# A change to a kernel

A Trainium2 kernel in raw Bass. Each change is traced through the code before it is run; then its result is given, and at the end why.

## The inputs

From the reference program:

~~~python
kernel_name = 'mk_prb_d1_jaxref_r8_f8fe02'
_drawn_inputs = setup_inputs
def setup_inputs(seed: int=0):
    np.random.seed(seed)
    _w = jnp.asarray
    def _L0_attn_setup():
        import jax, jax.numpy as jnp
        import numpy as np
        B, N, D = (2, 1024, 128)
        H = 16
        HD = D // H
        EPS = 1e-06
        def _feature_map(a):
            return jax.nn.elu(a) + 1.0
        key = jax.random.key(seed)
        ks = jax.random.split(key, 5)
        scale = 1.0 / np.sqrt(D)
        return {'x': jax.random.normal(ks[0], (B, N, D), dtype=jnp.float32), 'Wq': jax.random.normal(ks[1], (D, D), dtype=jnp.float32) * scale, 'Wk': jax.random.normal(ks[2], (D, D), dtype=jnp.float32) * scale, 'Wv': jax.random.normal(ks[3], (D, D), dtype=jnp.float32) * scale, 'Wo': jax.random.normal(ks[4], (D, D), dtype=jnp.float32) * scale}
    _L0_attn_in = _L0_attn_setup()
    def _L0_ffn_setup():
        import jax, jax.numpy as jnp
        import numpy as np
        E, D, F = (8, 128, 512)
        B, S = (4, 256)
        def _layernorm(x, g, b, eps=1e-05):
            mu = jnp.mean(x, axis=-1, keepdims=True)
            var = jnp.var(x, axis=-1, keepdims=True)
            return (x - mu) * jax.lax.rsqrt(var + eps) * g + b
        key = jax.random.key(seed)
        ks = jax.random.split(key, 5)
        return {'input_features': jax.random.normal(ks[0], (B, S, D), jnp.float32), 'centroids': jax.random.normal(ks[1], (E, D), jnp.float32) * 0.1, 'ln_g': jnp.ones((E, D), jnp.float32), 'ln_b': jnp.zeros((E, D), jnp.float32), 'w1': jax.random.normal(ks[2], (E, F, D), jnp.float32) * (1.0 / np.sqrt(D).astype(np.float32)), 'b1': jnp.zeros((E, F), jnp.float32), 'w2': jax.random.normal(ks[3], (E, D, F), jnp.float32) * (1.0 / np.sqrt(F).astype(np.float32)), 'b2': jnp.zeros((E, D), jnp.float32)}
    _L0_ffn_in = _L0_ffn_setup()
    _d = {'L0_attn_x': _L0_attn_in['x'], 'L0_attn_Wq': _L0_attn_in['Wq'], 'L0_attn_Wk': _L0_attn_in['Wk'], 'L0_attn_Wv': _L0_attn_in['Wv'], 'L0_attn_Wo': _L0_attn_in['Wo'], 'L0_ffn_centroids': _L0_ffn_in['centroids'], 'L0_ffn_ln_g': _L0_ffn_in['ln_g'], 'L0_ffn_ln_b': _L0_ffn_in['ln_b'], 'L0_ffn_w1': _L0_ffn_in['w1'], 'L0_ffn_b1': _L0_ffn_in['b1'], 'L0_ffn_w2': _L0_ffn_in['w2'], 'L0_ffn_b2': _L0_ffn_in['b2']}
    _x0 = _d['L0_attn_x']
    _d['L0_attn_x'] = jax.random.normal(jax.random.fold_in(jax.random.key(seed), 1), (16, 256, 128), dtype=_x0.dtype)
    del _x0
    return _d
def setup_inputs(seed=0):
    import zlib
    import numpy as np
    out = dict(_drawn_inputs(seed))
    spreads = {'L0_ffn_ln_g': (1.0, 0.2),
     'L0_ffn_ln_b': (0.0, 0.276),
     'L0_ffn_b1': (0.0, 0.284),
     'L0_ffn_b2': (0.0, 0.1)}
    factors = {'L0_attn_Wq': 7.135, 'L0_attn_Wk': 3.773}
    for name, (base, spread) in spreads.items():
        noise = np.random.default_rng([zlib.crc32(name.encode()), seed]).standard_normal(out[name].shape)
        drawn = base * np.exp(spread * noise) if base else spread * noise
        out[name] = jnp.asarray(drawn.astype(out[name].dtype))
    for name, factor in factors.items():
        out[name] = (out[name] * factor).astype(out[name].dtype)
    return out
~~~

## The kernel

This version passes the check below. Parts that the changes do not touch are left out, as marked.

~~~python
import concourse.bass as bass
from concourse import mybir
from contextlib import ExitStack
def linear_attention_and_routed_experts(
    nc, x_dram, wq_dram, wk_dram, wv_dram, wo_dram, cent_dram, g_dram, b_dram, w1_dram, b1_dram, w2_dram, b2_dram, out_dram,
):
    f32, bf16, i32 = mybir.dt.float32, mybir.dt.bfloat16, mybir.dt.int32
    ALU = mybir.AluOpType
    ACT = mybir.ActivationFunctionType
    AX = mybir.AxisListType
    P = 128
    NB, NS, D = x_dram.shape
    NTOK = NB * NS
    NT = NTOK // P
    TB = NS // P
    _, FC, E = b1_dram.shape
    F = FC * P
    H = 16
    HD = D // H
# ... lines 20 to 26 stand in the diff
    X_FIRST = 4
    TG = 4
# ... lines 29 to 56 stand in the diff
            return ctx.enter_context(nc.sbuf_tensor(name, shape, dt))
# ... lines 58 to 67 stand in the diff
        b1 = sb("b1", [P, FC, E])
        b2 = sb("b2", [P, E * D])
        ident = sb("ident", [P, P])
        head_mask = sb("head_mask", [P, KVW])
# ... lines 72 to 84 stand in the diff
        z = sb("z", [P, NT, ZW])
        base = sb("base", [P, NT, D])
        xnT = sb("xnT", [P, NT * P])
        stats = sb("stats", [P, 2, TC, 6])
        ms_a, ms_b = sb("ms_a", [P, 3, TC]), sb("ms_b", [P, 2, TC])
        mean = sb("mean", [P, NT])
# ... lines 91 to 94 left out
        rstd = sb("rstd", [P, NCH, 2, TC])
# ... lines 96 to 101 left out
        first = sb("first", [P, NT])
        chosen = sb("chosen", [P, E, NT], bf16)
        upto = sb("upto", [P, E * NT + 1])
# ... lines 105 to 122 stand in the diff
        q_neg, q_exp = k_neg, k_exp
        feat_q = sb("feat_q", [P, 2, TB * P])
# ... lines 125 to 127 left out
        rows = z
# ... lines 129 to 132 left out
        weight = sb("weight", [P, 2, 1])
        y_own = sb("y_own", [P, 2, D])
# ... lines 135 to 141 stand in the diff
        y_in = [sem(f"y_in{c}") for c in range(PIECES)]
        summed = sem("summed")
# ... lines 144 to 160 stand in the diff
        ht_done, ht_copied, att_done, base_ready = (sem(n) for n in ("ht_done", "ht_copied", "att_done", "base_ready"))
        turn_done, rowsT_ready, zt_ready, h_done, h_ready, y_done, y_own_ready, weight_ready, y_ready = (
            sem(n) for n in ("turn_done", "rowsT_ready", "zt_ready", "h_done", "h_ready", "y_done", "y_own_ready", "weight_ready", "y_ready"))
        block = ctx.enter_context(nc.Block())
        def wait_for(eng, s, n):
# ... lines 166 to 175 stand in the diff
            def __init__(self, eng):
                self.eng, self.loaded = eng, {}
# ... lines 178 to 182 left out
            def expert(self, s):
                v, at = self.word(s)
                return (v >> at) & 7 if at else v & 7
            def tile(self, s):
                v, at = self.word(s)
# ... lines 188 to 200 stand in the diff
            sp.dma_start(b1[:, :, :], b1_dram).then_inc(bias_in, 16)
# ... lines 202 to 210 stand in the diff
                sp.dma_start(w1_now[:, s % W1_RING, :], w1_dram[:, bass.ds(e * F, F)]).then_inc(w1_in[s % W1_RING], 16)
            sp.wait_ge(expert_ready, 1)
# ... lines 213 to 215 left out
            sp.wait_ge(y_out, 16 * NT)
            for c in range(PIECES):
                part = slice(c * TP, (c + 1) * TP)
                sp.dma_start(y_back[:, part, 0:D], y_t[:, part, :]).then_inc(y_in[c], 16)
# ... lines 220 to 231 stand in the diff
            pool.wait_ge(const_step, 3)
            g.affine_select(out=ident[:, :], in_=ident[:, :], compare_op=ALU.not_equal, fill=1.0, base=0,
                            pattern=[[-1, P]], channel_multiplier=1).then_inc(ident_ready, 1)
# ... lines 235 to 240 left out
            for col, shape in ((head_mask[:, 0:D], [0, HD]), (head_mask[:, D:KVW], [0, 1])):
                v = col.rearrange("p (h j) -> p h j", h=H)
                g.affine_select(out=v, in_=v, compare_op=ALU.is_ge, fill=0.0, base=HD - 1,
                                pattern=[[HD, H], shape], channel_multiplier=-1).then_inc(const_ready, 1)
            g.affine_select(out=before[:, :], in_=before[:, :], compare_op=ALU.is_ge, fill=0.0, base=-1,
                            pattern=[[1, P]], channel_multiplier=-1).then_inc(const_ready, 1)
            g.iota(rank_e[:, :, :], pattern=[[-1, E], [0, NT]], base=E, channel_multiplier=0, **fine).then_inc(const_ready, 1)
# ... lines 248 to 264 stand in the diff
                    out=rows[:, t, :], out_offset=None, in_=z_dram,
                    in_offset=bass.IndirectOffsetOnAxis(ap=token_at[:, t:t + 1], axis=0),
                ).then_inc(gather_in[t % AHEAD], 16)
            def scatter(t):
                pool.wait_ge(y_ready, min(t + E, NSTEP))
                g.indirect_dma_start(
                    out=y_dram, out_offset=bass.IndirectOffsetOnAxis(ap=token_at[:, t:t + 1], axis=0),
                    in_=y_rows[:, t, :], in_offset=None,
# ... lines 273 to 283 stand in the diff
            a = nc.scalar
            def sqrt_of(c):
                act.wait_ge(var_ready, c + 1)
                a.activation(std[:, c, :, :], var_e[:, c, :, :], ACT.Sqrt).then_inc(std_ready, 1)
            def copy_xnT(gr):
                act.wait_ge(xt_done, gr + 1)
                a.activation(xnT[:, gr * TG * P:(gr + 1) * TG * P], bank[gr % 2][:, :], ACT.Copy).then_inc(xnT_ready, 1)
# ... lines 291 to 294 left out
            def normalise(gr):
                act.wait_ge(rstd_ready, gr * TG // TC + 1)
# ... lines 297 to 334 stand in the diff
                exp_of_k(b, b % 2)
            def exp_of_q(b, par):
                act.wait_ge(q_done, b + 1)
                wait_for(act, q_ready, b - 1)
                a.activation(q_neg[:, par, :], bank[Q][:, 0:TB * P], ACT.Relu, scale=-1.0).then_inc(q_neg_ready, 1)
                act.wait_ge(q_neg_ready, b + 1)
                a.activation(q_exp[:, par, :], q_neg[:, par, :], ACT.Exp, scale=-1.0).then_inc(q_exp_ready, 1)
            def copy_headsT(b, par):
                act.wait_ge(ht_done, b + 1)
                a.activation(headsT[:, par, :], bank[HT][:, 0:TB * P], ACT.Copy).then_inc(ht_copied, 1)
            def hidden(s, par, e):
                act.wait_ge(h_done, s + 1)
                for c in range(FC):
                    last = a.activation(hT[:, par, c * P:(c + 1) * P], bank[2 + par][:, c * P:(c + 1) * P], ACT.Relu,
                                        bias=b1[:, c, bass.ds(e, 1)])
                last.then_inc(h_ready, 1)
# ... lines 351 to 357 stand in the diff
            steps = Steps(act)
            copy_rowsT(0)
            copy_rowsT(1)
            for s in range(NSTEP):
                if (b := batch(s, 0)) is not None:
                    exp_of_q(b, b % 2)
                if s + 2 < NT:
                    copy_rowsT(s + 2)
# ... lines 366 to 371 stand in the diff
            pe.wait_ge(ident_ready, 1)
            def transpose_x(gr):
                pe.wait_ge(xn_by_dve, gr + 1)
                pe.wait_ge(xn_by_act, gr + 1)
                wait_for(pe, xnT_ready, gr - 1)
# ... lines 377 to 405 stand in the diff
                t_.matmul(bank[RANKS][:, E * NT:2 * E * NT], ones[:, :], hot, start=True, stop=True).then_inc(ranks_done, 1)
            def tokens():
                pe.wait_ge(tile_val_ready, 2)
                for t in range(NT):
                    if t % TH == 0:
                        pe.wait_ge(lane_ready, t // TH + 1)
                    last = t_.matmul(bank[TOKENS][:, 0:2 * NT], lane_hot[:, :, t], tile_val[:, :, :, t].rearrange("p a s -> p (a s)"),
# ... lines 413 to 445 stand in the diff
                t_.matmul(bank[Q][:, 0:TB * P], wq[:, :], xnT[:, b * (TB * P):(b + 1) * (TB * P)], start=True, stop=True)\
# ... lines 447 to 452 stand in the diff
                                   start=True, stop=True)
                mm.then_inc(num_done, 1)
            def turn_heads(b, par):
                pe.wait_ge(heads_ready, b + 1)
                wait_for(pe, ht_copied, b)
                for j in range(TB):
                    mm = t_.transpose(bank[HT][:, j * P:(j + 1) * P], heads[:, par, j, :], ident[:, :])
                mm.then_inc(ht_done, 1)
            def out_project(b, par):
                pe.wait_ge(ht_copied, b + 1)
                wait_for(pe, base_ready, b)
                for j in range(TB):
                    mm = t_.matmul(bank[OUT][:, j * D:(j + 1) * D], headsT[:, par, j * P:(j + 1) * P], wo[:, :],
                                   start=True, stop=True)
                mm.then_inc(att_done, 1)
# ... lines 468 to 471 left out
            def hidden(s, par):
                pe.wait_ge(zt_ready, s + 1)
                pe.wait_ge(w1_in[s % W1_RING], 16 * (s // W1_RING + 1))
                for c in range(FC):
                    last = t_.matmul(bank[2 + par][:, c * P:(c + 1) * P], w1_now[:, s % W1_RING, c * P:(c + 1) * P], zT[:, par, :],
                                     start=True, stop=True)
                last.then_inc(h_done, 1)
            def second(s, par, e):
                pe.wait_ge(h_ready, s + 1)
                wait_for(pe, y_own_ready, s if y_bank(s) == y_bank(s - 1) else s - 1)
                for c in range(FC):
# ... lines 483 to 489 stand in the diff
            steps = Steps(pe)
            turn_rows(0)
            turn_rows(1)
            for s in range(NSTEP + 1):
# ... lines 494 to 502 left out
                    second(s - 1, (s - 1) % 2, steps.expert(s - 1))
                if (b := batch(s, 2)) is not None:
# ... lines 505 to 510 stand in the diff
            def statistics(c):
                if c < NCH:
                    dve.wait_ge(x_in[c] if c else x_first_in, 16)
                    for j in range(TC):
                        if c == 0 and j == X_FIRST:
                            dve.wait_ge(x_in[c], 16)
# ... lines 517 to 557 left out
                        yield
# ... lines 559 to 564 stand in the diff
            for c in range(NCH):
# ... lines 566 to 572 left out
            def sum_rows(c):
                part = slice(c * TC, (c + 1) * TC)
                dve.wait_ge(xn_by_act, (c + 1) * TC // TG)
                dve.wait_ge(xn_by_dve, (c + 1) * TC // TG)
                v_.tensor_tensor(base[:, part, :], x[:, part, :], xn[:, part, :], ALU.add).then_inc(sum_ready, 1)
            steps_done = [0]
            def then(ins):
                steps_done[0] += 1
                ins.then_inc(route, 1)
                dve.wait_ge(route, steps_done[0])
            ahead = upto[:, 0:E * NT].rearrange("p (e t) -> p e t", e=E)
# ... lines 584 to 591 stand in the diff
                    dve.wait_ge(const_ready, 4)
                then(v_.tensor_tensor(rt_a[:, :, part], aff.rearrange("p t e -> p e t"),
                                      aff_max[:, part].unsqueeze(1).to_broadcast([P, E, TC]), ALU.is_equal))
                then(v_.tensor_tensor(rt_b[:, :, part], rt_a[:, :, part], rank_e[:, :, part], ALU.mult))
                then(v_.tensor_reduce(first[:, part], rt_b[:, :, part].rearrange("p e t -> p t e"), AX.X, ALU.max))
                last = v_.tensor_tensor(chosen[:, :, part], rank_e[:, :, part], first[:, part].unsqueeze(1).to_broadcast([P, E, TC]), ALU.is_equal)
# ... lines 598 to 607 stand in the diff
                then(v_.tensor_tensor_scan(upto[:, 1:], ones_f[:, :], total_p, 0.0, ALU.mult, ALU.add))
                then(v_.tensor_tensor(rt_b[:, :, :], ahead, rank_p, ALU.add))
                then(v_.tensor_tensor(rt_a[:, :, :], rt_b[:, :, :], chosen[:, :, :], ALU.mult))
                then(v_.tensor_reduce(pos[:, :], rt_a[:, :, :].rearrange("p e t -> p t e"), AX.X, ALU.add))
                then(v_.tensor_scalar(pos_up[:, :], pos[:, :], -(P - 1) / 2.0, TO_TILES, ALU.add, ALU.add))
# ... lines 613 to 653 stand in the diff
            sum_rows(3)
            def features_k(b):
                dve.wait_ge(sum_ready, b * TB // TC + 1)
# ... lines 657 to 671 stand in the diff
                v_.scalar_tensor_tensor(feat_q[:, par, :], bank[Q][:, 0:TB * P], 0.0, q_exp[:, par, :], ALU.max, ALU.add)\
                  .then_inc(q_ready, 1)
            def divide(b, par, between):
                dve.wait_ge(num_done, b + 1)
                nd = bank[NUM][:, 0:TB * KVW].rearrange("p (j c) -> p j c", j=TB)
                v_.tensor_scalar(den[:, :, :], nd[:, :, D:KVW], EPS_ATT, None, ALU.add).then_inc(den_ready, 1)
# ... lines 678 to 685 left out
            def add_attention(b):
                dve.wait_ge(att_done, b + 1)
                dve.wait_ge(sum_ready, NCH)
                two = base[:, b * TB:(b + 1) * TB, :]
                v_.tensor_tensor(two, bank[OUT][:, 0:TB * D].rearrange("p (j d) -> p j d", j=TB), two, ALU.add).then_inc(base_ready, 1)
            def turned(s, par, e, tile):
                dve.wait_ge(rowsT_ready, min(s + 1, NT))
                wait_for(dve, h_done, s - 1)
                v_.tensor_scalar(zT[:, par, :], one(rowsT, tile), ln_g[:, bass.ds(e, 1)], ln_b[:, bass.ds(e, 1)],
# ... lines 695 to 703 stand in the diff
                dve.wait_ge(y_own_ready, s + 1)
                wait_for(dve, y_ready, s)
                v_.scalar_tensor_tensor(one(y_rows, tile), y_own[:, par, :], weight[:, par, :], one(y_rows, tile), ALU.mult, ALU.add)\
                  .then_inc(y_ready, 1)
# ... lines 708 to 713 stand in the diff
                if s >= 2:
# ... lines 715 to 722 left out
                add = (lambda: add_attention(done)) if done is not None else (lambda: None)
                if b is not None:
# ... lines 725 to 730 stand in the diff
                dve.wait_ge(base_ready, NB)
                v_.tensor_tensor(base[:, part, :], base[:, part, :], y_back[:, part, 0:D], ALU.add).then_inc(summed, 1)
def kernel(L0_attn_x, L0_attn_Wq, L0_attn_Wk, L0_attn_Wv, L0_attn_Wo, L0_ffn_centroids, L0_ffn_ln_g, L0_ffn_ln_b,
# ... lines 734 to 737 left out
    P = 128
    x = np.ascontiguousarray(L0_attn_x)
    w1, b1, w2 = (np.asarray(v) for v in (L0_ffn_w1, L0_ffn_b1, L0_ffn_w2))
    E, F, D = w1.shape
# ... lines 742 to 762 left out
~~~

## The check

Each version is built for the chip and then run in the instruction-level simulator with its race detector on. The run must end, and the outputs must be finite and agree with the reference within bounds. A version can fail by a data race, a semaphore race, a deadlock, NaN or inf, wrong values, a read of memory that it has not written, or a refusal by the build. The simulator fills memory that was never written with NaN and refuses most reads of bytes that still belong to an earlier tile. The race detector takes semaphore waits and drains, with what follows from them, as order. Queue order serves between TensorE's matmuls and transposes, except in the row-tile case below; on another engine it does not order a compute instruction's write after an earlier compute instruction's read, whatever the distance. It also counts as data races, when nothing orders them, two engines on one PSUM bank and 32-partition quadrant, reads included; two matmuls from different row tiles of one tiling mode into one bank and quadrant; and two Pool instructions in which different Q7 cores both read or both write the same 16 partitions, the cores being counted from each operand's start partition. A wait on an engine's compute instruction covers its earlier compute instructions. Most reads of SBUF or PSUM bytes last written under another tensor's name are refused, padding included.

## Change 1, to the kernel above

~~~diff
--- before.py
+++ after.py
@@ -20,7 +20,7 @@
     KVW = D + H
     NSTEP = NT + E - 1
     ZW = D + 4
-    Z_ALPHA, Z_RANK = D, D + 1
+    Z_ALPHA = D
     EPS_LN, EPS_ATT = 1e-5, 1e-6
     NCH = 4
     TC = NT // NCH
@@ -29,28 +29,31 @@
     XN_ACT = 1
     NG = NT // TG
     LAG = 1
-    V_BANKS = 2
-    V_EARLY, V_MID = 2, 12
+    V_BANKS = 3
+    Z_DVE = 2
+    Z_LATE = 1
+    K_EARLY = 6
+    KV_PER_BANK = 3
     KV_BANKS = 2
     KV_LAG = 3
     AHEAD = 4
     W1_RING = 4
-    HALVES = 2
-    TH = NT // HALVES
+    PARTS = 4
+    TH = NT // PARTS
     PER_WORD = 3
-    SPAN = 2
-    BEHIND = 14
+    IN_STEPS = 14
+    Q_AHEAD = 7
     PIECES = 8
     TP = NT // PIECES
     TO_TILES = 1.5 * P * 2.0 ** 23
     WORDS = NSTEP // PER_WORD
     assert D == P and TB == 2 and NSTEP == WORDS * PER_WORD and 8 * NT <= 256 and E == 8
-    x_t = x_dram.rearrange("b (j p) d -> p (b j) d", p=P)
-    out_t = out_dram.rearrange("b (j p) d -> p (b j) d", p=P)
+    x_t = x_dram.rearrange("b (p j) d -> p b j d", p=P)
+    out_t = out_dram.rearrange("b (p j) d -> p b j d", p=P)
     z_dram = nc.dram_tensor("z_rows", (NTOK, ZW), f32, kind="Internal").ap()
     y_dram = nc.dram_tensor("y_rows_out", (NTOK, D), f32, kind="Internal").ap()
-    y_t = y_dram.rearrange("(t p) d -> p t d", p=P)
-    z_t = z_dram.rearrange("(t p) d -> p t d", p=P)
+    y_t = y_dram.rearrange("(p t) d -> p t d", p=P)
+    z_t = z_dram.rearrange("(p t) d -> p t d", p=P)
     ctx = ExitStack()
     with ctx:
         def sb(name, shape, dt=f32):
@@ -58,10 +61,10 @@
         def sem(name):
             return ctx.enter_context(nc.semaphore(name))
         bank = [ctx.enter_context(nc.psum_tensor(f"bank{i}", [P, 512], f32)) for i in range(8)]
-        AFF, RANKS, TOKENS = (4, 5, 6, 7), 4, 5
+        RANKS, TOKENS, KV_EARLY, KV_LATE = 7, 4, 5, 2
         ZT, Q, NUM, HT, OUT = 0, 1, 4, 5, 7
-        wq, wk, wv, wo = (sb(n, [P, D]) for n in ("wq", "wk", "wv", "wo"))
-        cent = sb("cent", [P, E])
+        wq, wk, wo = (sb(n, [P, D]) for n in ("wq", "wk", "wo"))
+        cent_wv = sb("cent_wv", [P, E + D])
         ln_g, ln_b = sb("ln_g", [P, E]), sb("ln_b", [P, E])
         w1_now = sb("w1_now", [P, W1_RING, F])
         w2 = sb("w2", [P, E * FC * D])
@@ -72,13 +75,16 @@
         before = sb("before", [P, P], bf16)
         ones = sb("ones", [P, P], bf16)
         lane_neg = sb("lane_neg", [P, P, NT], bf16)
+        lane_row = sb("lane_row", [P, P], bf16)
         tile_start = sb("tile_start", [P, NT, NT], bf16)
+        start_row = sb("start_row", [P, NT], bf16)
         tile_no = sb("tile_no", [P, NT], bf16)
         part_no = sb("part_no", [P, 1])
         rank_e = sb("rank_e", [P, E, NT])
         ones_f = sb("ones_f", [P, E * NT])
         reach = sb("reach", [P, NSTEP, E - 1])
         step_8 = sb("step_8", [1, NSTEP])
+        step_pos = sb("step_pos", [P, NSTEP])
         place_in_word = sb("place_in_word", [1, PER_WORD])
         x = sb("x", [P, NT, D])
         xn = sb("xn", [P, NT, D])
@@ -105,18 +111,18 @@
         pos = sb("pos", [P, NT])
         pos_up = sb("pos_up", [P, NT])
         lo_neg, hi = sb("lo_neg", [P, NT], bf16), sb("hi", [P, NT], bf16)
-        lane_hot = sb("lane_hot", [P, P, NT], bf16)
+        lane_hot = lane_neg
         tile_hot = sb("tile_hot", [P, NT, NT], bf16)
         tile_val = sb("tile_val", [P, 2, NT, NT], bf16)
         tok_c = sb("tok_c", [P, 2, NT])
         token_at = sb("token_at", [P, NT], i32)
         starts = sb("starts", [P, E - 1])
         past = sb("past", [P, NSTEP, E - 1])
-        ex_f, ex_rank = sb("ex_f", [P, NSTEP]), sb("ex_rank", [P, NSTEP])
+        ex_f, row_pos, row_ex, own = (sb(n, [P, NSTEP]) for n in ("ex_f", "row_pos", "row_ex", "own"))
         code = sb("code", [1, NSTEP])
         code_p = sb("code_p", [1, NSTEP])
         word_f, word = sb("word_f", [1, WORDS]), sb("word", [1, WORDS], i32)
-        v_all = sb("v_all", [P, NT, KVW])
+        v_all = sb("v_all", [P, NT, E + KVW])
         feat_k = x
         kv_all = sb("kv_all", [P, NB, KVW])
         k_neg, k_exp = (sb(n, [P, 2, TB * P]) for n in ("k_neg", "k_exp"))
@@ -135,7 +141,7 @@
         y_rows = sb("y_rows", [P, NT, D])
         x_first_in = sem("x_first_in")
         x_in = [sem(f"x_in{c}") for c in range(NCH)]
-        cent_in, small_in, bias_in, attw_in, w2_in = (sem(n) for n in ("cent_in", "small_in", "bias_in", "attw_in", "w2_in"))
+        cent_wv_in, small_in, bias_in, attw_in, w2_in = (sem(n) for n in ("cent_wv_in", "small_in", "bias_in", "attw_in", "w2_in"))
         w1_in = [sem(f"w1_in{i}") for i in range(W1_RING)]
         z_out = sem("z_out")
         gather_in = [sem(f"gather_in{i}") for i in range(AHEAD)]
@@ -144,17 +150,20 @@
         out_done = sem("out_done")
         y_out = sem("y_out")
         const_step, const_ready, ident_ready = sem("const_step"), sem("const_ready"), sem("ident_ready")
-        aug_ready, y_zeroed = sem("aug_ready"), sem("y_zeroed")
+        aug_ready, y_zeroed, rows_ready, lane_full, starts_full = (
+            sem(n) for n in ("aug_ready", "y_zeroed", "rows_ready", "lane_full", "starts_full"))
         stat_done, chain, var_ready, std_ready = sem("stat_done"), sem("chain"), sem("var_ready"), sem("std_ready")
         xn_by_dve, xn_by_act, z_ready, rstd_ready = sem("xn_by_dve"), sem("xn_by_act"), sem("z_ready"), sem("rstd_ready")
-        xt_done, xnT_ready, aff_done = sem("xt_done"), sem("xnT_ready"), sem("aff_done")
+        z_by_dve = sem("z_by_dve")
+        xt_done, xnT_ready = sem("xt_done"), sem("xnT_ready")
         route, max_ready, sig_exp, chosen_ready, meta_ready = (
             sem(n) for n in ("route", "max_ready", "sig_exp", "chosen_ready", "meta_ready"))
         ranks_done, tok_done, index_ready, expert_ready = (sem(n) for n in ("ranks_done", "tok_done", "index_ready", "expert_ready"))
-        rank_read, lane_ready, tile_val_ready = sem("rank_read"), sem("lane_ready"), sem("tile_val_ready")
+        lane_ready, tile_val_ready, own_ready = sem("lane_ready"), sem("tile_val_ready"), sem("own_ready")
         v_done, v_copied = sem("v_done"), sem("v_copied")
         k_done, k_neg_ready, k_exp_ready, k_ready, kv_done, kv_ready = (
             sem(n) for n in ("k_done", "k_neg_ready", "k_exp_ready", "k_ready", "kv_done", "kv_ready"))
+        kv_early = sem("kv_early")
         sum_ready = sem("sum_ready")
         q_done, q_neg_ready, q_exp_ready, q_ready = (sem(n) for n in ("q_done", "q_neg_ready", "q_exp_ready", "q_ready"))
         num_done, den_ready, rden_ready, heads_ready = (sem(n) for n in ("num_done", "den_ready", "rden_ready", "heads_ready"))
@@ -166,10 +175,9 @@
             if n > 0:
                 eng.wait_ge(s, n)
         def y_bank(s):
-            return 6 if s < SPAN * NB + 2 else 6 + s % 2
+            return 6 if s < IN_STEPS + 4 else 6 + s % 2
         def batch(s, stage):
-            b, at = divmod(s - stage, SPAN)
-            return b if at == 0 and 0 <= b < NB else None
+            return s - stage if 0 <= s - stage < IN_STEPS else None
         def one(v, i):
             return v[:, bass.ds(i, 1), 0:D].rearrange("p a d -> p (a d)")
         class Steps:
@@ -188,13 +196,16 @@
                 return (v >> (at + 3)) & 31
         @block.sync
         def _(sp):
-            sp.dma_start(x[:, 0:X_FIRST, :], x_t[:, 0:X_FIRST, :]).then_inc(x_first_in, 16)
+            def load_x(first_t, last_t):
+                pairs = slice(first_t // TB, last_t // TB)
+                return sp.dma_start(x[:, first_t:last_t, :].rearrange("p (b j) d -> p b j d", j=TB), x_t[:, pairs, :, :])
+            load_x(0, X_FIRST).then_inc(x_first_in, 16)
             for c in range(NCH):
-                first_t = X_FIRST if c == 0 else c * TC
-                sp.dma_start(x[:, first_t:(c + 1) * TC, :], x_t[:, first_t:(c + 1) * TC, :]).then_inc(x_in[c], 16)
+                load_x(X_FIRST if c == 0 else c * TC, (c + 1) * TC).then_inc(x_in[c], 16)
                 if c == 0:
-                    sp.dma_start(cent[:, :], cent_dram).then_inc(cent_in, 16)
-            for dst, src in ((wv, wv_dram), (wk, wk_dram), (wq, wq_dram), (wo, wo_dram)):
+                    sp.dma_start(cent_wv[:, 0:E], cent_dram).then_inc(cent_wv_in, 16)
+                    sp.dma_start(cent_wv[:, E:E + D], wv_dram).then_inc(cent_wv_in, 16)
+            for dst, src in ((wk, wk_dram), (wq, wq_dram), (wo, wo_dram)):
                 sp.dma_start(dst[:, :], src).then_inc(attw_in, 16)
             for dst, src in ((ln_g, g_dram), (ln_b, b_dram)):
                 sp.dma_start(dst[:, :], src).then_inc(small_in, 16)
@@ -202,9 +213,11 @@
             sp.dma_start(b2[:, :], b2_dram.rearrange("e d -> (e d)").partition_broadcast(P)).then_inc(bias_in, 16)
             sp.dma_start(w2[:, :], w2_dram).then_inc(w2_in, 16)
             sp.wait_ge(aug_ready, 2)
-            sp.wait_ge(meta_ready, 2)
+            sp.wait_ge(meta_ready, 1)
             for c in range(NCH):
-                sp.wait_ge(z_ready, (c + 1) * TC // TG)
+                sp.wait_ge(z_ready, min((c + 1) * TC // TG, NG - Z_DVE))
+                if c == NCH - 1:
+                    sp.wait_ge(z_by_dve, Z_DVE)
                 sp.dma_start(z_t[:, c * TC:(c + 1) * TC, :], z[:, c * TC:(c + 1) * TC, :]).then_inc(z_out, 16)
             def fetch_w1(s, e):
                 wait_for(sp, h_done, s - W1_RING + 1)
@@ -220,12 +233,15 @@
             for c in range(PIECES):
                 part = slice(c * TP, (c + 1) * TP)
                 sp.wait_ge(summed, c + 1)
-                sp.dma_start(out_t[:, part, :], base[:, part, :]).then_inc(out_done, 16)
+                sp.dma_start(out_t[:, c * TP // TB:(c + 1) * TP // TB, :, :],
+                             base[:, part, :].rearrange("p (b j) d -> p b j d", j=TB)).then_inc(out_done, 16)
             sp.wait_ge(out_done, 16 * PIECES)
         @block.gpsimd
         def _(pool):
             g = nc.gpsimd
             fine = {"allow_small_or_imprecise_dtypes": True}
+            g.iota(lane_row[:, :], pattern=[[-1, P]], base=0, channel_multiplier=0, **fine).then_inc(rows_ready, 1)
+            g.iota(start_row[:, :], pattern=[[P, NT]], base=0, channel_multiplier=0, **fine).then_inc(rows_ready, 1)
             g.memset(ident[:, :], 0.0).then_inc(const_step, 1)
             g.memset(head_mask[:, :], 1.0).then_inc(const_step, 1)
             g.memset(before[:, :], 1.0).then_inc(const_step, 1)
@@ -248,17 +264,15 @@
             g.memset(ones[:, :], 1.0).then_inc(const_ready, 1)
             g.memset(ones_f[:, :], 1.0).then_inc(const_ready, 1)
             g.memset(upto[:, 0:1], 0.0).then_inc(const_ready, 1)
-            g.iota(part_no[:, :], pattern=[[0, 1]], base=0, channel_multiplier=1, **fine).then_inc(const_ready, 1)
+            g.iota(part_no[:, :], pattern=[[0, 1]], base=0, channel_multiplier=NT, **fine).then_inc(const_ready, 1)
             g.iota(tile_no[:, :], pattern=[[1, NT]], base=0, channel_multiplier=0, **fine).then_inc(const_ready, 1)
-            g.iota(tile_start[:, :, :], pattern=[[P, NT], [0, NT]], base=0, channel_multiplier=0, **fine).then_inc(const_ready, 1)
-            g.iota(lane_neg[:, :, :], pattern=[[-1, P], [0, NT]], base=0, channel_multiplier=0, **fine).then_inc(const_ready, 1)
             g.iota(reach[:, :, :], pattern=[[P, NSTEP], [-P, E - 1]], base=0, channel_multiplier=0, **fine).then_inc(const_ready, 1)
             g.iota(step_8[:, :], pattern=[[8, NSTEP]], base=0, channel_multiplier=0, **fine).then_inc(const_ready, 1)
+            g.iota(step_pos[:, :], pattern=[[P, NSTEP]], base=0, channel_multiplier=1, **fine).then_inc(const_ready, 1)
             for j in range(PER_WORD):
                 g.memset(place_in_word[:, j:j + 1], float(256 ** j)).then_inc(const_ready, 1)
-            g.memset(v_all[:, :, D:KVW], 1.0).then_inc(aug_ready, 1)
-            g.memset(z[:, :, Z_RANK + 1:ZW], 0.0).then_inc(aug_ready, 1)
-            g.memset(y_rows[:, :, :], 0.0).then_inc(y_zeroed, 1)
+            g.memset(v_all[:, :, E + D:E + KVW], 1.0).then_inc(aug_ready, 1)
+            g.memset(z[:, :, Z_ALPHA + 1:ZW], 0.0).then_inc(aug_ready, 1)
             def gather(t):
                 wait_for(pool, gather_in[t % AHEAD], 16 * (t // AHEAD))
                 g.indirect_dma_start(
@@ -273,11 +287,23 @@
                 ).then_inc(y_out, 16)
             pool.wait_ge(z_out, 16 * NCH)
             pool.wait_ge(index_ready, 1)
-            for t in range(NT):
+            gather(0)
+            for t in range(1, Q_AHEAD):
+                pool.wait_ge(k_ready, min(2 * t - 1, NB - K_EARLY))
                 gather(t)
-                if t >= BEHIND:
-                    scatter(t - BEHIND)
-            for t in range(NT - BEHIND, NT):
+            for s in range(NSTEP):
+                if s <= E:
+                    wait_for(pool, y_done, s)
+                    gather(Q_AHEAD + 2 * s)
+                    pool.wait_ge(h_done, s + 1)
+                    gather(Q_AHEAD + 2 * s + 1)
+                else:
+                    scatter(s - E - 1)
+                    t = Q_AHEAD + E + 1 + s
+                    if t < NT:
+                        wait_for(pool, y_done, s)
+                        gather(t)
+            for t in range(NSTEP - E - 1, NT):
                 scatter(t)
         @block.scalar
         def _(act):
@@ -297,38 +323,52 @@
                 for t in range(gr * TG, gr * TG + XN_ACT):
                     last = scaled_tile(xn, t, 0)
                 last.then_inc(xn_by_act, 1)
+            def expand_lanes():
+                act.wait_ge(rows_ready, 1)
+                a.activation(lane_neg[:, :, :], lane_row[:, :].unsqueeze(2).to_broadcast([P, P, NT]), ACT.Copy).then_inc(lane_full, 1)
             def twice_normalised(gr):
                 for t in range(gr * TG, (gr + 1) * TG):
                     last = scaled_tile(z, t, 1)
                 last.then_inc(z_ready, 1)
             def copy_v(b):
                 act.wait_ge(v_done, b + 1)
-                a.activation(v_all[:, TB * b:TB * (b + 1), 0:D],
-                             bank[2 + b % V_BANKS][:, 0:TB * D].rearrange("p (j d) -> p j d", j=TB), ACT.Copy).then_inc(v_copied, 1)
+                a.activation(v_all[:, TB * b:TB * (b + 1), 0:E + D],
+                             bank[2 + b % V_BANKS][:, 0:TB * (E + D)].rearrange("p (j d) -> p j d", j=TB), ACT.Copy).then_inc(v_copied, 1)
+            expand_lanes()
             sqrt_of(0)
             normalise(0)
             normalise(1)
             twice_normalised(0)
             sqrt_of(1)
-            for gr in range(NG):
-                copy_xnT(gr)
+            for gr in range(NG + LAG):
+                if gr < NG:
+                    copy_xnT(gr)
                 if gr + 2 < NG:
                     normalise(gr + 2)
+                for j in range(TG // TB):
+                    if gr >= LAG:
+                        copy_v((gr - LAG) * TG // TB + j)
                 if gr % 2 and (gr + 3) // 2 < NCH:
                     sqrt_of((gr + 3) // 2)
                     if (gr + 3) // 2 == NCH - 1:
                         a.activation(warm[:, :], mean[:, 0:1], ACT.Exp, scale=0.0)
-                if gr + 1 < NG - 1:
+                if gr + 1 < NG - Z_DVE - Z_LATE:
                     twice_normalised(gr + 1)
+            for gr in range(NG - Z_DVE - Z_LATE, NG - Z_DVE):
+                twice_normalised(gr)
             act.wait_ge(max_ready, NCH)
             a.activation(alpha_e[:, :], aff_max[:, :], ACT.Exp, scale=-1.0).then_inc(sig_exp, 1)
-            twice_normalised(NG - 1)
-            for b in range(NB):
-                copy_v(b)
             def exp_of_k(b, par):
                 act.wait_ge(k_done, b + 1)
-                wait_for(act, k_ready, b - 1)
+                if b < K_EARLY:
+                    act.wait_ge(sum_ready, b * TB // TC + 1)
+                    wait_for(act, kv_early, b - 1)
+                else:
+                    wait_for(act, kv_early, K_EARLY)
+                    wait_for(act, k_ready, b - 1 - K_EARLY)
                 a.activation(k_neg[:, par, :], bank[par][:, 0:TB * P], ACT.Relu, scale=-1.0).then_inc(k_neg_ready, 1)
+                if b < K_EARLY:
+                    a.activation(feat_k[:, TB * b:TB * (b + 1), :].rearrange("p j d -> p (j d)"), bank[par][:, 0:TB * P], ACT.Relu)
                 act.wait_ge(k_neg_ready, b + 1)
                 a.activation(k_exp[:, par, :], k_neg[:, par, :], ACT.Exp, scale=-1.0).then_inc(k_exp_ready, 1)
             for b in range(NB):
@@ -351,7 +391,7 @@
             def copy_rowsT(t):
                 act.wait_ge(turn_done, t + 1)
                 a.activation(rowsT[:, t, :], bank[ZT][:, 0:P], ACT.Copy).then_inc(rowsT_ready, 1)
-            act.wait_ge(k_ready, NB)
+            act.wait_ge(k_ready, NB - K_EARLY)
             act.wait_ge(sum_ready, NCH)
             act.wait_ge(bias_in, 16 * 2)
             act.wait_ge(expert_ready, 1)
@@ -366,6 +406,11 @@
                 hidden(s, s % 2, steps.expert(s))
                 if (b := batch(s, 2)) is not None:
                     copy_headsT(b, b % 2)
+            for i in range(NB - IN_STEPS + 2):
+                if IN_STEPS + i < NB:
+                    exp_of_q(IN_STEPS + i, (IN_STEPS + i) % 2)
+                if i >= 2:
+                    copy_headsT(IN_STEPS + i - 2, (IN_STEPS + i) % 2)
         @block.tensor
         def _(pe):
             t_ = nc.tensor
@@ -377,29 +422,25 @@
                 for j in range(TG):
                     last = t_.transpose(bank[gr % 2][:, j * P:(j + 1) * P], xn[:, gr * TG + j, :], ident[:, :])
                 last.then_inc(xt_done, 1)
-            def affinities(gr):
-                pe.wait_ge(xnT_ready, gr + 1)
-                for t in range(gr * TG, (gr + 1) * TG):
-                    last = t_.matmul(bank[AFF[t // TC]][:, t % TC * E:(t % TC + 1) * E], xnT[:, t * P:(t + 1) * P], cent[:, :],
-                                     start=True, stop=True)
-                last.then_inc(aff_done, 1)
             def values(b):
+                pe.wait_ge(xnT_ready, TB * b // TG + 1)
                 wait_for(pe, v_copied, b - V_BANKS + 1)
                 for j in range(TB):
                     t = TB * b + j
-                    last = t_.matmul(bank[2 + b % V_BANKS][:, j * D:(j + 1) * D], xnT[:, t * P:(t + 1) * P], wv[:, :],
+                    last = t_.matmul(bank[2 + b % V_BANKS][:, j * (E + D):(j + 1) * (E + D)], xnT[:, t * P:(t + 1) * P], cent_wv[:, :],
                                      start=True, stop=True)
                 last.then_inc(v_done, 1)
             for gr in range(NG):
                 transpose_x(gr)
                 if gr == LAG:
-                    pe.wait_ge(cent_in, 16)
-                if gr >= LAG:
-                    affinities(gr - LAG)
-            for gr in range(NG - LAG, NG):
-                affinities(gr)
+                    pe.wait_ge(cent_wv_in, 16 * 2)
+                for b in range((gr - LAG) * TG // TB, (gr - LAG + 1) * TG // TB):
+                    if b >= 0:
+                        values(b)
+            for b in range((NG - LAG) * TG // TB, NB):
+                values(b)
             def ranks():
-                pe.wait_ge(const_ready, 16)
+                pe.wait_ge(const_ready, 6)
                 pe.wait_ge(chosen_ready, 1)
                 hot = chosen[:, :, :].rearrange("p e t -> p (e t)")
                 t_.matmul(bank[RANKS][:, 0:E * NT], before[:, :], hot, start=True, stop=True)
@@ -413,33 +454,45 @@
                                      start=(t == 0), stop=(t == NT - 1))
                 last.then_inc(tok_done, 1)
             def project_k(b):
-                wait_for(pe, k_ready, b - 1)
+                pe.wait_ge(xnT_ready, NG)
+                if b < K_EARLY + 2:
+                    wait_for(pe, k_exp_ready, b - 1)
+                else:
+                    pe.wait_ge(k_ready, b - 1 - K_EARLY)
                 for j in range(TB):
                     t = TB * b + j
                     last = t_.matmul(bank[b % 2][:, j * P:(j + 1) * P], xnT[:, t * P:(t + 1) * P], wk[:, :], start=True, stop=True)
                 last.then_inc(k_done, 1)
+            def keys_values_early(b):
+                pe.wait_ge(k_exp_ready, b + 1)
+                wait_for(pe, v_copied, b + 1)
+                at = b % KV_PER_BANK * KVW
+                for j in range(TB):
+                    for part, feat in enumerate((feat_k[:, TB * b + j, :], k_exp[:, b % 2, j * P:(j + 1) * P])):
+                        last = t_.matmul(bank[KV_EARLY + b // KV_PER_BANK][:, at:at + KVW], feat, v_all[:, TB * b + j, E:E + KVW],
+                                         start=(j == 0 and part == 0), stop=(j == TB - 1 and part == 1))
+                last.then_inc(kv_early, 1)
             def keys_values(b):
-                pe.wait_ge(k_ready, b + 1)
-                wait_for(pe, kv_ready, b - KV_BANKS + 1)
+                pe.wait_ge(k_ready, b - K_EARLY + 1)
+                wait_for(pe, kv_ready, b - KV_BANKS + 1 if b >= K_EARLY + KV_BANKS else 0)
                 for j in range(TB):
-                    last = t_.matmul(bank[6 + b % KV_BANKS][:, 0:KVW], feat_k[:, TB * b + j, :], v_all[:, TB * b + j, :],
+                    last = t_.matmul(bank[KV_LATE + b % KV_BANKS][:, 0:KVW], feat_k[:, TB * b + j, :], v_all[:, TB * b + j, E:E + KVW],
                                      start=(j == 0), stop=(j == TB - 1))
                 last.then_inc(kv_done, 1)
-            pe.wait_ge(attw_in, 16 * 4)
-            for b in range(V_EARLY):
-                values(b)
+            pe.wait_ge(attw_in, 16 * 3)
+            pe.wait_ge(aug_ready, 1)
+            project_k(0)
+            project_k(1)
+            pe.wait_ge(v_copied, NB)
             ranks()
-            for b in range(V_EARLY, V_MID):
-                values(b)
+            for b in range(K_EARLY):
+                keys_values_early(b)
+                project_k(b + 2)
             tokens()
-            for b in range(V_MID, NB):
-                values(b)
-            pe.wait_ge(aug_ready, 2)
-            pe.wait_ge(v_copied, NB)
-            for i in range(NB + KV_LAG):
+            for i in range(K_EARLY + 2, NB + KV_LAG):
                 if i < NB:
                     project_k(i)
-                if i >= KV_LAG:
+                if i - KV_LAG >= K_EARLY:
                     keys_values(i - KV_LAG)
             def project_q(b):
                 wait_for(pe, q_ready, b)
@@ -447,6 +500,7 @@
                   .then_inc(q_done, 1)
             def num(b, par):
                 pe.wait_ge(q_ready, b + 1)
+                pe.wait_ge(kv_ready, NB)
                 wait_for(pe, heads_ready, b)
                 for j in range(TB):
                     mm = t_.matmul(bank[NUM][:, j * KVW:(j + 1) * KVW], feat_q[:, par, j * P:(j + 1) * P], kv_all[:, b, :],
@@ -483,7 +537,6 @@
                     last = t_.matmul(bank[y_bank(s)][:, 0:D], hT[:, par, c * P:(c + 1) * P],
                                      w2[:, bass.ds(e * (FC * D) + c * D, D)], start=(c == 0), stop=(c == FC - 1))
                 last.then_inc(y_done, 1)
-            pe.wait_ge(kv_ready, NB)
             pe.wait_ge(index_ready, 1)
             pe.wait_ge(w2_in, 16)
             pe.wait_ge(expert_ready, 1)
@@ -505,6 +558,16 @@
                     turn_heads(b, b % 2)
                 if (b := batch(s, 3)) is not None:
                     out_project(b, b % 2)
+            for i in range(NB - IN_STEPS + 3):
+                b = IN_STEPS + i
+                if b < NB:
+                    project_q(b)
+                if 0 <= b - 1 - IN_STEPS and b - 1 < NB:
+                    num(b - 1, (b - 1) % 2)
+                if 0 <= b - 2 - IN_STEPS and b - 2 < NB:
+                    turn_heads(b - 2, b % 2)
+                if 0 <= b - 3 - IN_STEPS and b - 3 < NB:
+                    out_project(b - 3, (b - 3) % 2)
         @block.vector
         def _(dve):
             v_ = nc.vector
@@ -559,6 +622,9 @@
             def finish(work):
                 for _ in work:
                     pass
+            v_.memset(y_rows[:, :, :], 0.0).then_inc(y_zeroed, 1)
+            dve.wait_ge(rows_ready, 2)
+            v_.tensor_copy(tile_start[:, :, :], start_row[:, :].unsqueeze(2).to_broadcast([P, NT, NT])).then_inc(starts_full, 1)
             finish(statistics(0))
             filling = statistics(1)
             moments(0, filling)
@@ -584,8 +650,8 @@
             rank_p = bank[RANKS][:, 0:E * NT].rearrange("p (e t) -> p e t", e=E)
             def choose(c):
                 part = slice(c * TC, (c + 1) * TC)
-                aff = bank[AFF[c]][:, 0:TC * E].rearrange("p (t e) -> p t e", t=TC)
-                dve.wait_ge(aff_done, (c + 1) * TC // TG)
+                aff = v_all[:, part, 0:E]
+                dve.wait_ge(v_copied, (c + 1) * TC // TB)
                 v_.tensor_reduce(aff_max[:, part], aff, AX.X, ALU.max).then_inc(max_ready, 1)
                 dve.wait_ge(max_ready, c + 1)
                 if c == 0:
@@ -598,10 +664,14 @@
                 if c == NCH - 1:
                     last.then_inc(chosen_ready, 1)
             def weights():
-                v_.tensor_copy(z[:, :, Z_RANK:Z_RANK + 1], first[:, :].unsqueeze(2)).then_inc(meta_ready, 1)
                 dve.wait_ge(sig_exp, 1)
                 then(v_.tensor_scalar(alpha_1[:, :], alpha_e[:, :], 1.0, None, ALU.add))
                 v_.reciprocal(z[:, :, Z_ALPHA:Z_ALPHA + 1], alpha_1[:, :].unsqueeze(2)).then_inc(meta_ready, 1)
+            def twice_normalised(gr):
+                for t in range(gr * TG, (gr + 1) * TG):
+                    c, j = t // TC, t % TC
+                    last = v_.tensor_scalar(z[:, t, 0:D], x[:, t, :], mean[:, t:t + 1], rstd[:, c, 1, j:j + 1], ALU.subtract, ALU.mult)
+                last.then_inc(z_by_dve, 1)
             def positions():
                 dve.wait_ge(ranks_done, 1)
                 total_p = bank[RANKS][:, E * NT:2 * E * NT]
@@ -613,41 +683,51 @@
                 v_.tensor_scalar(hi[:, :], pos_up[:, :], -TO_TILES, None, ALU.add)
                 then(v_.scalar_tensor_tensor(lo_neg[:, :], pos_up[:, :], -TO_TILES, pos[:, :], ALU.add, ALU.subtract))
             def hot_tiles():
-                dve.wait_ge(const_ready, 16)
+                dve.wait_ge(const_ready, 8)
+                dve.wait_ge(starts_full, 1)
                 then(v_.tensor_tensor(tile_hot[:, :, :], tile_start[:, :, :], hi[:, :].unsqueeze(1).to_broadcast([P, NT, NT]), ALU.is_equal))
                 v_.tensor_scalar(tile_val[:, 0, :, :], tile_hot[:, :, :], part_no[:, :], None, ALU.mult).then_inc(tile_val_ready, 1)
                 v_.tensor_tensor(tile_val[:, 1, :, :], tile_hot[:, :, :], tile_no[:, :].unsqueeze(1).to_broadcast([P, NT, NT]), ALU.mult)\
                   .then_inc(tile_val_ready, 1)
             def hot_lanes():
-                for h in range(HALVES):
+                dve.wait_ge(lane_full, 1)
+                for h in range(PARTS):
                     part = slice(h * TH, (h + 1) * TH)
                     v_.tensor_tensor(lane_hot[:, :, part], lane_neg[:, :, part], lo_neg[:, part].unsqueeze(1).to_broadcast([P, P, TH]),
                                      ALU.is_equal).then_inc(lane_ready, 1)
             def slot_tokens():
                 dve.wait_ge(tok_done, 1)
                 then(v_.tensor_copy(tok_c[:, :, :], bank[TOKENS][:, 0:2 * NT].rearrange("p (a s) -> p a s", a=2)))
-                v_.scalar_tensor_tensor(token_at[:, :], tok_c[:, 1, :], float(P), tok_c[:, 0, :], ALU.mult, ALU.add).then_inc(index_ready, 1)
+                v_.tensor_tensor(token_at[:, :], tok_c[:, 1, :], tok_c[:, 0, :], ALU.add).then_inc(index_ready, 1)
             def staircase():
+                dve.wait_ge(const_ready, 14)
                 then(v_.tensor_scalar(starts[:, :], upto[:, NT:(E - 1) * NT + 1:NT], float(NTOK - 1), None, ALU.min))
                 then(v_.tensor_tensor(past[:, :, :], reach[:, :, :], starts[:, :].unsqueeze(1).to_broadcast([P, NSTEP, E - 1]), ALU.is_gt))
                 then(v_.tensor_reduce(ex_f[:, :], past[:, :, :], AX.X, ALU.add))
-                v_.tensor_scalar(ex_rank[:, :], ex_f[:, :], -1.0, float(E), ALU.mult, ALU.add)
                 then(v_.scalar_tensor_tensor(code[:, :], ex_f[0:1, :], -7.0, step_8[:, :], ALU.mult, ALU.add))
                 then(v_.tensor_tensor(code_p[:, :].rearrange("p (w j) -> p w j", j=PER_WORD),
                                       code[:, :].rearrange("p (w j) -> p w j", j=PER_WORD),
                                       place_in_word[:, :].unsqueeze(1).to_broadcast([1, WORDS, PER_WORD]), ALU.mult))
                 then(v_.tensor_reduce(word_f[:, :], code_p[:, :].rearrange("p (w j) -> p w j", j=PER_WORD), AX.X, ALU.add))
                 v_.tensor_copy(word[:, :], word_f[:, :]).then_inc(expert_ready, 1)
+            def owners():
+                then(v_.scalar_tensor_tensor(row_pos[:, :], ex_f[:, :], -float(P), step_pos[:, :], ALU.mult, ALU.add))
+                then(v_.tensor_tensor(past[:, :, :], row_pos[:, :].unsqueeze(2).to_broadcast([P, NSTEP, E - 1]),
+                                      upto[:, NT:(E - 1) * NT + 1:NT].unsqueeze(1).to_broadcast([P, NSTEP, E - 1]), ALU.is_ge))
+                then(v_.tensor_reduce(row_ex[:, :], past[:, :, :], AX.X, ALU.add))
+                v_.tensor_tensor(own[:, :], row_ex[:, :], ex_f[:, :], ALU.is_equal).then_inc(own_ready, 1)
             choose(0)
-            sum_rows(0)
             choose(1)
-            sum_rows(1)
+            for gr in range(NG - Z_DVE, NG):
+                twice_normalised(gr)
             choose(2)
             choose(3)
+            sum_rows(0)
+            positions()
             weights()
-            positions()
             hot_tiles()
             hot_lanes()
+            sum_rows(1)
             staircase()
             slot_tokens()
             sum_rows(2)
@@ -657,15 +737,23 @@
                 dve.wait_ge(k_exp_ready, b + 1)
                 v_.scalar_tensor_tensor(feat_k[:, TB * b:TB * (b + 1), :].rearrange("p j d -> p (j d)"), bank[b % 2][:, 0:TB * P], 0.0,
                                         k_exp[:, b % 2, :], ALU.max, ALU.add).then_inc(k_ready, 1)
+            def mask_kv_early(i):
+                some = slice(i * KV_PER_BANK, (i + 1) * KV_PER_BANK)
+                dve.wait_ge(kv_early, (i + 1) * KV_PER_BANK)
+                v_.tensor_tensor(kv_all[:, some, :], bank[KV_EARLY + i][:, 0:KV_PER_BANK * KVW].rearrange("p (b c) -> p b c", c=KVW),
+                                 head_mask[:, :].unsqueeze(1).to_broadcast([P, KV_PER_BANK, KVW]), ALU.mult).then_inc(kv_ready, KV_PER_BANK)
             def mask_kv(b):
-                dve.wait_ge(kv_done, b + 1)
-                v_.tensor_tensor(kv_all[:, b, :], bank[6 + b % KV_BANKS][:, 0:KVW], head_mask[:, :], ALU.mult).then_inc(kv_ready, 1)
-            dve.wait_ge(z_ready, NG)
-            for i in range(NB + KV_LAG + 1):
+                dve.wait_ge(kv_done, b - K_EARLY + 1)
+                v_.tensor_tensor(kv_all[:, b, :], bank[KV_LATE + b % KV_BANKS][:, 0:KVW], head_mask[:, :], ALU.mult).then_inc(kv_ready, 1)
+            dve.wait_ge(z_ready, NG - Z_DVE)
+            for i in range(K_EARLY, NB + KV_LAG + 1):
                 if i < NB:
                     features_k(i)
-                if i > KV_LAG:
+                if i < K_EARLY + K_EARLY // KV_PER_BANK:
+                    mask_kv_early(i - K_EARLY)
+                if i - KV_LAG - 1 >= K_EARLY:
                     mask_kv(i - KV_LAG - 1)
+            owners()
             def features_q(b, par):
                 dve.wait_ge(q_exp_ready, b + 1)
                 wait_for(dve, num_done, b - 1)
@@ -695,9 +783,8 @@
                                  ALU.mult, ALU.add).then_inc(zt_ready, 1)
             def result(s, par, e, tile):
                 dve.wait_ge(y_done, s + 1)
-                v_.tensor_scalar(weight[:, par, :], rows[:, bass.ds(tile, 1), Z_RANK:Z_RANK + 1].rearrange("p a d -> p (a d)"),
-                                 ex_rank[:, s:s + 1], rows[:, bass.ds(tile, 1), Z_ALPHA:Z_ALPHA + 1].rearrange("p a d -> p (a d)"),
-                                 ALU.is_equal, ALU.mult).then_inc(weight_ready, 1)
+                v_.tensor_tensor(weight[:, par, :], own[:, s:s + 1], rows[:, bass.ds(tile, 1), Z_ALPHA:Z_ALPHA + 1].rearrange("p a d -> p (a d)"),
+                                 ALU.mult).then_inc(weight_ready, 1)
                 v_.tensor_tensor(y_own[:, par, :], bank[y_bank(s)][:, 0:D], b2[:, bass.ds(e * D, D)], ALU.add).then_inc(y_own_ready, 1)
             def accumulate(s, par, tile):
                 dve.wait_ge(weight_ready, s + 1)
@@ -708,6 +795,7 @@
             dve.wait_ge(small_in, 16 * 2)
             dve.wait_ge(bias_in, 16 * 2)
             dve.wait_ge(y_zeroed, 1)
+            dve.wait_ge(own_ready, 1)
             steps = Steps(dve)
             turned(0, 0, steps.expert(0), steps.tile(0))
             for s in range(NSTEP + 2):
@@ -725,6 +813,16 @@
                     divide(b, b % 2, add)
                 else:
                     add()
+            def nothing():
+                pass
+            for i in range(NB - IN_STEPS + 3):
+                b = IN_STEPS + i
+                if b < NB:
+                    features_q(b, b % 2)
+                if 0 <= b - 1 - IN_STEPS and b - 1 < NB:
+                    divide(b - 1, (b - 1) % 2, nothing)
+                if 0 <= b - 3 - IN_STEPS and b - 3 < NB:
+                    add_attention(b - 3)
             for c in range(PIECES):
                 part = slice(c * TP, (c + 1) * TP)
                 dve.wait_ge(y_in[c], 16)
~~~

### Trace

1. Hunks in order.
- Constants: Z_RANK goes; V_BANKS 3, K_EARLY 6, PARTS 4, IN_STEPS 14. `x_t`/`out_t` become `b (p j) d`; `z_t`/`y_t` become `(p t)`.
- Banks: RANKS 7, TOKENS 4, KV_EARLY 5 (and 6), KV_LATE 2 (and 3).
- Buffers: `cent_wv` merges two; new `lane_row`, `start_row`, `step_pos`, `row_pos`, `row_ex`, `own`; `lane_hot = lane_neg`; `v_all` gains E columns.
- SP: 4-D loads; new z waits. Pool: fewer `const_ready` increments, new gather/scatter order.
- ACT: `expand_lanes`, `copy_v` inside the loop, early k features, a tail. PE: `values` carries affinities, `keys_values_early`, a `kv_ready` wait moved into `num`, a tail.
- DVE: y_rows memset, `tile_start` copy, `twice_normalised`, `mask_kv_early`, `owners`, a tail.

2. Space. The second [P,P,NT] bf16 tensor goes (8192 bytes per partition); `v_all` grows 32*8*4 = 1024 and the other additions are under 1.5 KiB. SBUF use falls.

3. `const_ready` counts. The order is head_mask 1-2, before 3, rank_e 4, ones 5, ones_f 6, upto 7, part_no 8, tile_no 9, reach 10, step_8 11, step_pos 12, place_in_word 13-15. The old list gives 16, matching the old wait. `hot_tiles` waits only for 8 yet reads `tile_no` (9), and `staircase` waits for 14 yet reads place_in_word's third column (15). Is that a race? PE runs `pe.wait_ge(aug_ready, 1)` before `ranks()`. That increment sits on a Pool memset issued after every constant, and a wait on it covers the engine's earlier compute instructions. DVE then does `dve.wait_ge(ranks_done, 1)` in `positions`, before both readers. The order reaches tile_no, upto column 0 and place_in_word.

4. Token numbering. Tile t = 2b+j, lane p holds token 256b+2p+j; `out_t` uses the same map, and attention sums over a batch without order. z row p*32+t is `part_no` (32p, at most 4064, exact in bf16) plus `tile_no`. `token_at` adds them. `start_row` reaches 3968 = 31*128, exact too. SP pairs 0:2, 2:4, then 4 per chunk cover 16 batches; output pieces take pairs 2c:2c+2.

5. z. ACT does group 0, groups 1-4 in the loop (`gr + 1 < 5`), then 5: z_ready 6. DVE does 6 and 7, which are tiles 24-31, chunk 3. SP waits min(2,6), min(4,6), 6, and 6 plus z_by_dve 2. Columns 129-131 come from the memset and 128 from the reciprocal (meta_ready 1). DVE's reads of its own mean and rstd follow `dve.wait_ge(max_ready, c + 1)`, a later DVE instruction. How `scaled_tile` forms its affine is in lines left out; the DVE form uses the same `rstd` index 1.

6. V with affinities. Each bank holds 2*136 = 272 columns. `values(3)` reuses bank 2 after v_copied 1. PE at gr=1 transposes, then does values 0,1; ACT at gr=1 copies xnT(1), then v 0,1. The last PE trip is values 14,15 after xnT_ready 8, and ACT's trip gr=8 copies them. No cycle. `choose(c)` waits v_copied 4(c+1) and reads `v_all[:, part, 0:E]`. Columns 136-151 are the memset that aug_ready covers.

7. Early keys. relu(k) and exp(-k_neg) go through two matmuls per tile, which is relu(k)+exp(min(k,0)) by linearity. ACT writes `feat_k` (= x) tiles 0-11. Other readers: sum_rows and earlier DVE work are covered by `sum_ready` 1 for b=0..3 and 2 for b=4,5. ACT itself read those tiles for z groups 0-2, and queue order does not order that write. k_done comes from a PE that waited xnT_ready 8, set by `copy_xnT(7)`, issued after twice_normalised(2). That closes it.

8. Reuse of k_neg/k_exp: b=2 waits kv_early 1, whose PE instruction waited k_exp_ready 1; b=6 waits kv_early 6; b=8 waits k_ready 1, features_k(6). Banks 0/1: project_k(7) waits k_exp_ready 6, project_k(8) waits k_ready 1. Accumulation: three sums of 144 columns fill 432 of bank 5 or 6. The Trainium skill's PSUM page says first_mm clears bits and not data; each sum finishes before the next starts, so none is lost.

9. `kv_ready` gets 3, 3, then ten ones: 16 = NB. keys_values(8) waits 7, which is mask_kv(6). An increment of 3 on a compute instruction: the Trainium skill's overview states 1 for compute semaphores. The code already uses plain `then_inc(sem, n)`, but no refusal of 3 on DVE can be derived from what is printed; this remains a risk.

10. Cycle check. DVE: choose(3), sum_rows(0), positions, weights, lanes, sum_rows(1), staircase, slot_tokens. PE: project_k 0,1, ranks, early 0-5, tokens. Early 4 needs sum_ready 2, issued before DVE stops at tok_done. sig_exp precedes exp_of_k on ACT. Nothing circles.

11. In-place `lane_hot`: input and output have identical access, after `lane_full`; four 8-column parts match `t // TH + 1`. PE reads each part after its increment.

12. Removed `pe.wait_ge(kv_ready, NB)`. ZT bank 0 and Q bank 1: keys_values(15) waited k_ready 10, every features_k. Hidden uses banks 2/3, last read by mask_kv; `zt_ready` comes from `turned`, later on DVE. kv_all is guarded by the wait now in `num`. Bank 6 follows through h_ready; bank 4's token read is covered by index_ready.

13. Gathers: 0, 1-6 (k_ready 1,3,5,7,9,10), then 7-24 for s=0..8, and 25-31 for s=9..15. Scatters 0-29, then 30,31. scatter(s-9) waits y_ready s-1 and the gathers run well ahead of the step's row, so no deadlock.

14. Owners. Step s handles tile s-ex; row_pos = 128(s-ex)+p, and the count of starts at or below it is the row's expert, so `own` equals the old rank comparison. `past` is rewritten after `then` has waited for its reader; `own_ready` is waited.

15. Steps. Batch b projects at s=b and out_project(13) is at s=16; y goes to bank 7 first at step 19, whose h_ready follows `turned(19)` on DVE. The exact place of add_attention(13) is left out, but the margin over the old threshold grew. Divide(b) writing heads waits num_done b+1, after turn_heads(b-2) on PE. Tail: PE i=0 q14; 1 q15,num14; 2 num15,turn14; 3 turn15,out14; 4 out15. DVE features 14,15, divide at i=1,2, add at 3,4; ACT copies at i=2,3. Tail bank 7 follows heads_ready, after every result on DVE.

16. Weighing. The short counts at `const_ready` 8 and 14 looked worst, and `aug_ready` through `ranks_done` closes them. The riskiest new access is ACT's write of feat_k over x, closed by `pe.wait_ge(xnT_ready, NG)` with the `sum_ready` wait. What remains is the increment by 3 and lines left out. The forecast is that it passes.

Verdict before the run: it passes the check (chance of passing: 76 in 100).

### Result

The version passed the check. It also gave the right result on a Trainium2 chip.

## Why change 1 passed

A near version deadlocked:

~~~text
DeadlockException: Deadlock detected!
simulate(): machine quiescent with 7 timeline(s) still parked — deadlock:
  Core 0: PL waits for an instruction of its own.
  Core 0: PL is stuck at I-652 (RegisterMove, just before kernel.py:278): gather_in0 (Sem115) is 32 and must be >= 64. PL I-653 (DMACopy, kernel.py:278) would add 16, but comes 1 instruction after this wait, on the same engine; 5 more instructions would add to it.
  Core 0: SP is stuck at I-205 (RegisterAlu, just before kernel.py:224): h_done (Sem186) is 6 and must be >= 7. PE I-3191 (Matmult, kernel.py:528) would add 1, but comes 6 instructions after I-3184, where PE is stuck; 32 more instructions would add to it.
[cut]
~~~

From that version to this one:

~~~diff
--- before.py
+++ after.py
@@ -293,13 +293,15 @@
                 gather(t)
             for s in range(NSTEP):
-                if s >= E + 1:
+                if s <= E:
+                    wait_for(pool, y_done, s)
+                    gather(Q_AHEAD + 2 * s)
+                    pool.wait_ge(h_done, s + 1)
+                    gather(Q_AHEAD + 2 * s + 1)
+                else:
                     scatter(s - E - 1)
-                else:
-                    pool.wait_ge(h_done, s + 1)
-                    gather(Q_AHEAD + s)
-                t = Q_AHEAD + E + 1 + s
-                if t < NT:
-                    wait_for(pool, y_done, s)
-                    gather(t)
+                    t = Q_AHEAD + E + 1 + s
+                    if t < NT:
+                        wait_for(pool, y_done, s)
+                        gather(t)
             for t in range(NSTEP - E - 1, NT):
                 scatter(t)
~~~

The easiest place to break was Pool's gather order. `gather(t)` waits `gather_in[t % AHEAD]` for `16 * (t // AHEAD)`; with AHEAD 4 this counts every earlier gather of that slot, so a slot's gathers must be issued in rising t. That rule comes from the code.

In the near version trip s=0 issued gather(7) and then gather(16), since 7+8+1+0 = 16. Slot 0 then held gathers 0 and 4, hence 32, while gather(16) needs 64, from 0, 4, 8 and 12. The message shows this: `gather_in0 (Sem115) is 32 and must be >= 64`. The adder it names is the DMA just behind the wait, and the "5 more" fit gathers 8, 12, 20, 24 and 28. With tile 8 never fetched, PE likely stopped at that tile's turn (its line is left out), leaving h_done at 6 and SP waiting for 7.

Here `gather(Q_AHEAD + 2 * s)` and `gather(Q_AHEAD + 2 * s + 1)` give 7 to 24 over s=0..8, and `Q_AHEAD + E + 1 + s` gives 25 to 31 over s=9..15. The order is strictly rising. Before the `h_done` wait of s+1, tiles through 7+2s are issued; the near run suggests PE needs only s+2 by then, so that wait closes no cycle.

The trace in hindsight. Step 13 decided the deadlock question: it recounts correctly as 0, 1-6, 7-24, 25-31, and scatters 0-29 then 30, 31. But its reason, "the gathers run well ahead of the step's row", never tests the slot wait on `gather_in`, the one that hung the near version; its listed order is what satisfies that wait.

The result settles step 9's doubt: `then_inc(kv_ready, KV_PER_BANK)` builds and runs, in the simulator and on the chip, and 3+3+10 = 16 holds. Steps 5 and 15 leaned on left-out lines (`scaled_tile`, the place of add_attention(13)). Step 8's and step 12's counts hold.

To carry over. When gathers that share a ring of semaphores are reordered, list the issue order and check each slot's wait against the increments already issued on that queue, as well as the cross-engine waits.
